# Binarised convolution with normalisation and residual, then a 3x3 involution

A Trainium2 kernel in raw Bass, and a series of changes to it. Each change is traced through the code, then its result is given.

Each tile holds two images' channels on 128 partitions, and five engine programs walk the same list `units`, where `COURSE`, `EARLY` and `PROLOGUE` say in which unit a step is issued. The scalar and vector engines normalise and binarise `xb`; the tensor engine runs the sign convolutions through `dw_diag` and the `pw` matrices into `dw_ps` and a three-slot ring `tap_ps`. The result is added back into `xb`, normalised again into `q`, and the vector engine multiplies nine tap planes per quarter into `prod`, or, for the ninth plane of some quarters, back into `tap_ps`. GpSimd adds the planes of every quarter but the last into `ob`, and the sync engine loads tiles, mirrors `q` and stores quarters. Cross-engine order is kept by semaphores; in the unit loops most awaited values are counted per tile, job, quarter or unit.

## The inputs

The reference program's inputs, by name, type and shape:

~~~text
x: float32 [32, 64, 56, 56]
L0_conv_dw_weight: float32 [64, 1, 3, 3]
L0_conv_prelu1_a: float32 [64]
L0_conv_bn1_gamma: float32 [64]
L0_conv_bn1_beta: float32 [64]
L0_conv_bn1_mean: float32 [64]
L0_conv_bn1_var: float32 [64]
L0_conv_pw_weight: float32 [64, 64]
L0_conv_prelu2_a: float32 [64]
L0_conv_bn2_gamma: float32 [64]
L0_conv_bn2_beta: float32 [64]
L0_conv_bn2_mean: float32 [64]
L0_conv_bn2_var: float32 [64]
L1_conv_W: float32 [576, 64]
L1_conv_b: float32 [576]
~~~

## The kernel

This version passes the check below. Parts that the changes do not touch are left out, as marked.

~~~python
from contextlib import ExitStack
import concourse.bass as bass
from concourse import mybir
F32 = mybir.dt.float32
BF16 = mybir.dt.bfloat16
FP16 = mybir.dt.float16
U32 = mybir.dt.uint32
ALU = mybir.AluOpType
ACT = mybir.ActivationFunctionType
AX = mybir.AxisListType
P = 128
RING = 4
X_RING = 3
EPS = 1e-5
def preact_involution_kernel(nc, x, dw, a1, gam1, bet1, mu1, var1, pw, a2, gam2, bet2, mu2, var2, W, b, out):
    B, C, H, WD = x.shape
    KK = 9
    NPIX = H * WD
    TILES = B * C // P
    ROWS = 7
    CH = ROWS * WD
    CHUNKS = H // ROWS
    QUARTERS = CHUNKS // 2
    QP = 2 * CH
    QR = 2 * ROWS
    HP, WP = H + 2, WD + 2
    UNITS = QUARTERS * KK
    SLOTS = 3
    JOBS = CHUNKS // 2
    N_GROUP = 2 * NPIX
    BUFS = 3
    PLANES = 9
    PAIR_K = KK - 1
# ... lines 34 to 36 left out
    with ExitStack() as ctx:
        def sb(name, shape, dt):
            return ctx.enter_context(nc.sbuf_tensor(name, shape, dt))
        def sem(name):
            return ctx.enter_context(nc.semaphore(name))
        xb = sb("xb", [P, X_RING, NPIX], F32)
        signs = sb("signs", [P, 2, HP, WP], BF16)
        q = sb("q", [P, 2, HP, WP], F32)
        mirror = sb("mirror", [P, 2, QUARTERS, ROWS, WP], F32)
        unused = sb("unused", [P, NPIX], BF16)
        ab = sb("ab", [P, 2, 2, 2, CH], BF16)
        prod = sb("prod", [P, BUFS, PLANES, QP], F32)
        ob = sb("ob", [P, 2, QP], F32)
        st = sb("st", [P, RING, 29], F32)
        prm_rows = sb("prm_rows", [10, P], F32)
        prm = sb("prm", [P, 10], F32)
        ident = sb("ident", [P, P], FP16)
        ident_bf = sb("ident_bf", [P, P], BF16)
        pw_k = sb("pw_k", [P, P], BF16)
        dw_diag = sb("dw_diag", [P, KK, P], BF16)
        pw_block = sb("pw_block", [P, P], BF16)
        pw_a = sb("pw_a", [P, P], BF16)
        pw_b = sb("pw_b", [P, P], BF16)
        ident_sg = sb("ident_sg", [P, P], BF16)
        pw_a_sg = sb("pw_a_sg", [P, P], BF16)
# ... lines 62 to 69 left out
        RAW = KK * C + C + 2 * KK
        raw = prod[:, 0, 0, 0:RAW]
        LARGE = KK * C + KK
# ... lines 73 to 75 left out
        tap_ps = ctx.enter_context(nc.psum_tensor("tap_ps", [P, SLOTS, 2, 512], F32))
        dw_ps = ctx.enter_context(nc.psum_tensor("dw_ps", [P, 2, 512], F32))
# ... lines 78 to 86 left out
        sums = sb("sums", [P, 2, JOBS], F32)
        scaled = sb("scaled", [P, JOBS], F32)
        squares = sb("squares", [P, JOBS], F32)
        scaled_squares = sb("scaled_squares", [P, JOBS], F32)
        def c_(n):
            return col[:, n:n + 1]
        def two(n):
            return col[:, n:n + 2]
        def p_(n):
            return prm[:, n:n + 1]
        signed_in, rows_in, w_in, prm_turned = sem("signed_in"), sem("rows_in"), sem("w_in"), sem("prm_turned")
        ident_ready, ident32_ready, pads_ready, half_ready = sem("ident_ready"), sem("ident32_ready"), sem("pads_ready"), sem("half_ready")
        rows_too = sem("rows_too")
        squared = sem("squared")
        x_first, sum0_half, signs_part = sem("x_first"), sem("sum0_half"), sem("signs_part")
        pool_set, dve_set, act_set = sem("pool_set"), sem("dve_set"), sem("act_set")
        var_eps_ready, rs_ready, signs_ready, signs_set = sem("var_eps_ready"), sem("rs_ready"), sem("signs_ready"), sem("signs_set")
        bias_ready, w_turned, pw_turned, k_ready, pwk_ready = sem("bias_ready"), sem("w_turned"), sem("pw_turned"), sem("k_ready"), sem("pwk_ready")
        consts_ready, w_copied = sem("consts_ready"), sem("w_copied")
        x_loaded = [sem(f"x_loaded{i}") for i in range(X_RING)]
        sum0_done, nm0_done, sq0_done, var0_done, r0_done = sem("sum0_done"), sem("nm0_done"), sem("sq0_done"), sem("var0_done"), sem("r0_done")
        signs_done, inv_z_done, ratio_done = sem("signs_done"), sem("inv_z_done"), sem("ratio_done")
        sum1_done, nm1_done, sq1_done, var1_done, r1_done = sem("sum1_done"), sem("nm1_done"), sem("sq1_done"), sem("var1_done"), sem("r1_done")
        shuffled = [sem(f"shuffled_{name}") for name in ("mean0", "var0", "mean1", "var1")]
        pow0_done, pow1_done, r0_step, r1_step = sem("pow0_done"), sem("pow1_done"), sem("r0_step"), sem("r1_step")
# ... lines 112 to 120 left out
        stored = [sem("stored0"), sem("stored1")]
        def wait(eng, s, value):
            if value > 0:
                eng.wait_ge(s, value)
        class Tile:
            def __init__(self, n):
                self.n, self.slot, self.x_slot, self.par = n, n % RING, n % X_RING, n % 2
                self.first, self.last = n == 0, n == TILES - 1
            def count(self, per, plus=0):
                return self.n * per + plus
            def rounds(self, per=16):
                return (self.n // X_RING + 1) * per
        def tiles(place, g, delay=0):
            for n in range(TILES):
                if UNITS * n + EARLY.get(n, {}).get(place, COURSE[place]) + delay == g:
                    yield Tile(n)
        def jobs(g, delay):
            for j in range(JOBS):
                for t in tiles(f"job{j}", g, delay):
                    yield t, j
        def quarters(g, delay):
            qq, rest = divmod(g - delay, KK)
            if not rest and 0 <= qq < TILES * QUARTERS:
                yield Tile(qq // QUARTERS), qq % QUARTERS
        def taps(g):
            if 0 <= g < TILES * UNITS:
                yield Tile(g // UNITS), g % UNITS
        units = range(-2 * UNITS - 4, TILES * UNITS + 2 * UNITS)
        def quarter(t, qq):
            return t.n * QUARTERS + qq
        def dve_sums(t):
            return t.n == 1
        def on_pool(g):
            return g % 2 == 1 and g < (TILES - 1) * QUARTERS
        def pooled(g):
            return sum(on_pool(n) for n in range(g + 1))
        def kept(g):
            return g + 1 - pooled(g)
        def planes(g):
            return [prod[:, g % BUFS, n, :] for n in range(PLANES)]
        def in_ring(t, j):
            return t.first and j % 2 == 1
        def dw_banks(t, j):
            return tap_ps[:, slots["dw", j][0], :, :] if in_ring(t, j) else dw_ps[:, :, :]
# ... lines 165 to 186 left out
        def rows3(ap):
            return ap.rearrange("p (a b) -> p a b", b=WD)
        def once(place, g):
            return PROLOGUE[place] == g
        def row(eng, n, v, landed=rows_in):
            eng.dma_start(prm_rows[n:n + 1, :].rearrange("o (s c) -> o s c", s=2),
                          v.rearrange("(o c) -> o c", o=1).unsqueeze(1).broadcast_to([1, 2, C])).then_inc(landed, 16)
        block = ctx.enter_context(nc.Block())
        @block.sync
        def _(sp):
            row(sp, 4, var1)
            sp.dma_start(dw_raw, dw.rearrange("c a i j -> c (a i j)").unsqueeze(0).broadcast_to([2, C, KK])).then_inc(signed_in, 16)
            sp.dma_start(pw_raw, pw.unsqueeze(0).broadcast_to([2, C, C])).then_inc(signed_in, 16)
            sp.dma_start(xb[:, 0, 0:NPIX // 2], x_t[0, :, 0:NPIX // 2]).then_inc(x_first, 16)
            sp.dma_start(xb[:, 0, NPIX // 2:NPIX], x_t[0, :, NPIX // 2:NPIX]).then_inc(x_loaded[0], 16)
            sp.dma_start(xb[:, 1, :], x_t[1]).then_inc(x_loaded[1], 16)
            sp.dma_start(w_raw.rearrange("p (k i) -> p k i", k=KK),
                         W.rearrange("(c k) i -> c k i", k=KK).unsqueeze(0).broadcast_to([2, C, KK, C])).then_inc(w_in, 16)
            sp.dma_start(b_raw, b.rearrange("(c k) -> c k", k=KK).unsqueeze(0).broadcast_to([2, C, KK])).then_inc(w_in, 16)
            for n in range(2, X_RING):
                sp.dma_start(xb[:, n, :], x_t[n]).then_inc(x_loaded[n], 16)
            def store(t, qq):
                if t.last and qq == QUARTERS - 1:
                    sp.wait_ge(last_summed, 2)
                else:
                    sp.wait_ge(summed, quarter(t, qq) + 1)
                sp.dma_start(out_t[t.n, :, qq * QP:(qq + 1) * QP],
                             ob[:, qq % 2, :]).then_inc(stored[qq % 2], 16)
            def mirror_half(t, half):
                wait(sp, q_done, t.count(2, half + 1))
                for side in range(2):
                    own, other = slice(side * C, side * C + C), slice(P - C - side * C, P - side * C)
                    of_quarters = q[other, t.par, 1:1 + H, :].rearrange("p (q s r) w -> p q s r w", s=2, r=ROWS)
                    sp.dma_start(mirror[own, t.par, 2 * half:2 * half + 2, :, :],
                                 of_quarters[:, 2 * half:2 * half + 2, side, :, :]).then_inc(mirrored[half], 16)
            def load(t):
                sp.wait_ge(q_done, t.count(2, 2 - 2 * X_RING))
                sp.dma_start(xb[:, t.x_slot, :], x_t[t.n]).then_inc(x_loaded[t.x_slot], 16)
            for g in units:
                for t, qq in quarters(g, OUT_DELAY + 1):
                    store(t, qq)
                for half in range(2):
                    for t in tiles(f"q{half}", g, 1):
                        if half == 0:
                            wait(sp, taps_ready, t.count(UNITS, -UNITS))
                        mirror_half(t, half)
                for t in tiles("load", g):
                    if t.n >= X_RING:
                        load(t)
            for s in stored:
                sp.wait_ge(s, 16 * 2 * TILES)
        @block.gpsimd
        def _(pool):
            pool.memset(ident_f32[:], 0.0).then_inc(pool_set, 1)
            pool.memset(ident[:], 0.0).then_inc(pool_set, 1)
            pool.memset(minus_half[:], -0.5).then_inc(pool_set, 1)
            pool.memset(pw_block[:], 0.0).then_inc(half_ready, 1)
            for n, v in ((0, a1), (7, bet2), (8, mu2)):
                row(pool, n, v, rows_too)
            pool.wait_ge(pool_set, 3)
            pool.affine_select(out=ident_f32[:], in_=ident_f32[:], compare_op=ALU.not_equal, fill=1.0, base=0,
                               pattern=[[-1, P]], channel_multiplier=1).then_inc(ident32_ready, 1)
            pool.affine_select(out=ident[:], in_=ident[:], compare_op=ALU.not_equal, fill=1.0, base=0,
# ... lines 250 to 253 left out
            def s_(t, n):
                return st[:, t.slot, n:n + 1]
            def rstd(t, shuf, own, other, var, var_done, power, pow_done):
                wait(pool, shuf, t.count(1, 1))
                pool.tensor_scalar(s_(t, var), s_(t, own), s_(t, other), EPS * N_GROUP, ALU.add, ALU.add).then_inc(var_done, 1)
                wait(pool, var_done, t.count(1, 1))
                pool.tensor_tensor(s_(t, power), s_(t, var), minus_half[:, 0:1], ALU.pow).then_inc(pow_done, 1)
            def rstd0(t):
                rstd(t, shuffled[1], SQ0, SHV0, VAR0, var0_done, RP0, pow0_done)
            def rstd1(t):
                rstd(t, shuffled[3], SQ1, SHV1, VARIANCE1, var1_done, RP1, pow1_done)
            def fold(t, qq):
                g = quarter(t, qq)
                wait(pool, prod_done, KK * g + 6)
                pool.dma_start(prod[:, g % BUFS, 3:6, :], prod[:, g % BUFS, 0:3, :], accum_op=ALU.add,
                               max_dma_last_dim=6 * QP).then_inc(folded[g % BUFS], 16)
            def add67(t, qq):
                g = quarter(t, qq)
                pr = planes(g)
                if on_pool(g):
                    pool.wait_ge(prod_done, KK * g + 8)
                    pool.tensor_tensor(pr[6], pr[6], pr[7], ALU.add).then_inc(summed67_first, 1)
                else:
                    pool.wait_ge(paired, kept(g))
                    pool.tensor_tensor(pr[6], pr[6], pr[7], ALU.add).then_inc(summed67, 1)
            def add68(t, qq):
                g = quarter(t, qq)
                pr = planes(g)
                if on_pool(g):
                    pool.wait_ge(summed67_first, pooled(g))
                    pool.wait_ge(mean_added, pooled(g))
                    pool.tensor_tensor(pr[6], pr[6], pr[8], ALU.add).then_inc(summed67, 1)
            def add45(t, qq):
                g = quarter(t, qq)
                pr = planes(g)
                pool.wait_ge(folded[g % BUFS], 16 * (g // BUFS + 1))
                pool.tensor_tensor(pr[4], pr[4], pr[5], ALU.add).then_inc(summed45, 1)
            def add36(t, qq):
                g = quarter(t, qq)
                pr = planes(g)
                pool.wait_ge(summed67, g + 1)
                pool.tensor_tensor(pr[3], pr[3], pr[6], ALU.add).then_inc(summed36, 1)
            def final(t, qq):
                g = quarter(t, qq)
                pr = planes(g)
                wait(pool, stored[qq % 2], t.count(16 * 2, 16 * (qq // 2)))
                pool.wait_ge(summed45, g + 1)
                pool.wait_ge(summed36, g + 1)
                pool.tensor_tensor(ob[:, qq % 2, :], pr[3], pr[4], ALU.add).then_inc(summed, 1)
            for g in units:
                for what, delay in ((fold, FOLD_DELAY), (add67, ADD67_DELAY), (add68, ADD68_DELAY), (add45, ADD45_DELAY),
                                    (add36, ADD36_DELAY), (final, OUT_DELAY)):
                    for t, qq in quarters(g, delay):
                        if not (t.last and qq == QUARTERS - 1):
                            what(t, qq)
                for t in tiles("rstd0", g):
                    rstd0(t)
                for t in tiles("rstd1", g):
                    rstd1(t)
        @block.tensor
        def _(pe):
            pe.wait_ge(ident32_ready, 1)
            pe.wait_ge(rows_in, 16 * 7)
            pe.wait_ge(rows_too, 16 * 3)
            pe.matmul(tap_ps[:, 0, 0, 0:10], prm_rows[:], ident_f32[0:10, 0:10], start=True, stop=True).then_inc(prm_turned, 1)
            pe.wait_ge(ident_ready, 1)
            pe.wait_ge(signs_ready, 3)
            pe.matmul(tap_ps[:, 2, 0, 0:P], pw_block[:], ident_bf[:], start=True, stop=True)
            pe.matmul(tap_ps[:, 2, 0, P:2 * P], pw_block[:], ident_sg[:], start=True, stop=True).then_inc(pw_turned, 1)
            def turn_w():
                pe.wait_ge(w_in, 16 * 2)
                pe.wait_ge(ab_done, JOBS)
                for k in range(KK):
                    for side in range(2):
                        own = slice(side * C, side * C + C)
                        last = pe.matmul(dw_ps[own, k // 8, (k % 8) * C:(k % 8) * C + C], w_raw[own, k * C:k * C + C],
                                         ident_f32[own, own], start=True, stop=True)
                last.then_inc(w_turned, 1)
            def wait_slot(kind, number):
                before = slots[kind, number][1]
# ... lines 334 to 361 left out
            def add_to_last(k):
                g = TILES * QUARTERS - 1
                pe.wait_ge(ab_done, TILES * JOBS)
                pe.wait_ge(prod_done, KK * g + k + 1)
                for half in range(2):
                    mm = pe.matmul(dw_ps[:, half, 0:CH], ident_f32[:], prod[:, g % BUFS, k, half * CH:half * CH + CH],
                                   start=(k == 0), stop=(k == PAIR_K - 3))
                if k == PAIR_K - 3:
                    mm.then_inc(last_added, 1)
            def depthwise(t, j, taps):
                if t.n < 2 and taps.start == 0:
                    pe.wait_ge(signs_part, j + 1 if t.first else 5 + j // 2)
                    if t.n == 1 and j == 0:
                        pe.wait_ge(w_copied, 1)
# ... lines 376 to 378 left out
                if taps.start == 0:
                    if in_ring(t, j):
                        wait_slot("dw", j)
                    else:
                        wait(pe, ab_done, j - 1 if t.first else t.count(JOBS, j))
                for k in taps:
                    dy, dx = divmod(k, 3)
# ... lines 386 to 410 left out
                mm.then_inc(pw_ready, 1)
            def add_h(t, j):
                slot = slots["job", t.count(JOBS, j)][0]
                pe.wait_ge(relu_done, t.count(JOBS, j + 1))
                for n, pw_n in enumerate((pw_a_sg, pw_b_sg)):
                    for chunk in range(2):
                        own = slice(chunk * C, chunk * C + C)
                        for image in range(2):
                            to = slice(image * C, image * C + C)
                            mm = pe.matmul(tap_ps[to, slot, chunk, 0:CH], pw_n[own, own], ab[own, j % 2, n, image, :],
                                           start=False, stop=(n == 1), skip_group_check=True)
                mm.then_inc(h_ready, 1)
            for g in units:
                if once("turn_w", g):
                    turn_w()
                for t, u in taps(g):
                    unit(t, u)
                    if t.last and u in ADD_TO_LAST:
                        for k in ADD_TO_LAST[u]:
                            add_to_last(k)
                for part in range(3):
                    for t, j in jobs(g, part):
                        depthwise(t, j, range(3 * part, 3 * part + 3))
                for t, j in jobs(g, PW_DELAY):
                    pointwise(t, j)
# ... lines 436 to 438 left out
        def _(act):
            def acts(o, i, f, **kw):
                return nc.scalar.activation(o, i, f, **kw)
# ... lines 442 to 444 left out
            act.wait_ge(half_ready, 1)
            acts(dws[:], dw_raw, ACT.Sign).then_inc(act_set, 1)
            acts(pw_block[0:C, 0:C], pw_raw[0:C, :], ACT.Sign)
            acts(pw_block[C:P, C:P], pw_raw[C:P, :], ACT.Sign).then_inc(signs_ready, 1)
            def s_(t, n):
                return st[:, t.slot, n:n + 1]
            junk = [None]
            def junk_free(done, value):
                if junk[0]:
                    act.wait_ge(*junk[0])
                junk[0] = done, value
            def conv_act(t, j):
                act.wait_ge(dw_ready, t.count(JOBS, j + 1))
                wait(act, h_ready, t.count(JOBS, j - 1))
                if t.first and j == 0:
                    act.wait_ge(signs_set, 1)
                banks = dw_banks(t, j)
                acts(ab[:, j % 2, 0, :, :], banks[:, :, 0:CH], ACT.Sign, scale=c_(A_SC), bias=c_(A_BI))
                acts(ab[:, j % 2, 1, :, :], banks[:, :, 0:CH], ACT.Sign, scale=c_(B_SC), bias=c_(B_BI)).then_inc(ab_done, 1)
            def relu_act(t, j):
                slot = slots["job", t.count(JOBS, j)][0]
                act.wait_ge(pw_ready, t.count(JOBS, j + 1))
                bank = tap_ps[:, slot, :, 0:CH]
                acts(bank, bank, ACT.Relu, scale=c_(NEG_D), bias=c_(NEG_DK)).then_inc(relu_done, 1)
            def sum0_first(t):
                for part, ready in ((SUM0, x_first), (SUM0_B, x_loaded[0])):
                    half = slice(part // SUM0_B * NPIX // 2, (part // SUM0_B + 1) * NPIX // 2)
                    act.wait_ge(ready, 16)
                    acts(unused[:, half], xb[:, 0, half], ACT.Copy, scale=-1.0 / N_GROUP, accum_out=s_(t, part)).then_inc(sum0_half, 1)
                act.wait_ge(sum0_half, 2)
                acts(s_(t, SUM0), s_(t, SUM0), ACT.Identity, bias=s_(t, SUM0_B)).then_inc(sum0_done, 1)
                junk[0] = sum0_half, 2
            def sum0(t):
                if t.first:
                    sum0_first(t)
                    return
                act.wait_ge(x_loaded[t.x_slot], t.rounds())
                junk_free(sum0_done, t.count(1, 1))
                acts(unused[:], xb[:, t.x_slot, :], ACT.Copy, scale=-1.0 / N_GROUP, accum_out=s_(t, SUM0)).then_inc(sum0_done, 1)
            def square0(t):
                junk_free(sq0_done, t.count(1, 1))
                acts(unused[:], xb[:, t.x_slot, :], ACT.Square, bias=s_(t, NM0), accum_out=s_(t, SQ0)).then_inc(sq0_done, 1)
            def sum1(t):
                act.wait_ge(x1_done, t.count(JOBS, JOBS))
                wait(act, sum1_done, t.count(1, 0))
                acts(scaled[:], sums[:, t.par, :], ACT.Identity, scale=s_(t, NEG_ZS), bias=s_(t, HALF_B),
                     accum_out=s_(t, SUM1)).then_inc(sum1_done, 1)
            def square1(t):
                act.wait_ge(shuffled[2], t.count(1, 1))
                acts(s_(t, NM1), s_(t, SUM1), ACT.Identity, bias=s_(t, SH1)).then_inc(nm1_done, 1)
                act.wait_ge(nm1_done, t.count(2, 1))
                acts(s_(t, CEN1), s_(t, ZB), ACT.Identity, bias=s_(t, NM1)).then_inc(nm1_done, 1)
                act.wait_ge(nm1_done, t.count(2, 2))
                junk_free(sq1_done, t.count(1, 1))
                acts(unused[:], xb[:, t.x_slot, :], ACT.Square, scale=s_(t, ZS), bias=s_(t, CEN1), accum_out=s_(t, SQ1)).then_inc(sq1_done, 1)
            def signs_second(a, z):
                acts(signs[:, 1, 1 + a:1 + z, 1:1 + WD], rows3(xb[:, 1, :])[:, a:z, :], ACT.Sign,
                     bias=s_(Tile(1), NM0)).then_inc(signs_part, 1)
            def sign0(t):
                if not dve_sums(t):
                    act.wait_ge(shuffled[0], t.count(1, 1))
                    acts(s_(t, NM0), s_(t, SUM0), ACT.Identity, bias=s_(t, SH0)).then_inc(nm0_done, 1)
                act.wait_ge(nm0_done, t.count(1, 1))
                if t.n == 1:
# ... lines 509 to 518 left out
            def scales0(t):
                act.wait_ge(pow0_done, t.count(1, 1))
                if t.first:
                    act.wait_ge(consts_ready, 1)
                acts(s_(t, R0), s_(t, RP0), ACT.Copy, scale=float(N_GROUP) ** 0.5)
                acts(s_(t, ZS), s_(t, RP0), ACT.Copy, scale=float(N_GROUP) ** 0.5, bias=1.0).then_inc(r0_step, 1)
                act.wait_ge(r0_step, t.count(1, 1))
                acts(s_(t, ZB), s_(t, NM0), ACT.Identity, scale=s_(t, R0), bias=c_(Z_BI))
                acts(s_(t, NEG_ZS), s_(t, ZS), ACT.Copy, scale=-1.0 / N_GROUP).then_inc(r0_done, 1)
                act.wait_ge(r0_done, t.count(1, 1))
                acts(s_(t, HALF_B), s_(t, ZB), ACT.Copy, scale=-0.5 / JOBS)
            def q_pass(t):
                if t.first:
                    act.wait_ge(pads_ready, 8)
                    act.wait_ge(bias_ready, 1)
                act.wait_ge(pow1_done, t.count(1, 1))
                acts(s_(t, QS), s_(t, RP1), ACT.Copy, scale=float(N_GROUP) ** 0.5).then_inc(r1_step, 1)
                acts(s_(t, MEAN1), s_(t, NM1), ACT.Copy, scale=-1.0)
                act.wait_ge(r1_step, t.count(1, 1))
                acts(s_(t, QS_ZS), s_(t, QS), ACT.Copy, scale=s_(t, ZS))
                acts(s_(t, QB), s_(t, CEN1), ACT.Copy, scale=s_(t, QS)).then_inc(r1_done, 1)
                act.wait_ge(r1_done, t.count(1, 1))
                wait(act, prod_done, t.count(UNITS, -UNITS))
            def q_half(t, half):
                a, z = half * H // 2, (half + 1) * H // 2
                acts(q[:, t.par, 1 + a:1 + z, 1:1 + WD], rows3(xb[:, t.x_slot, :])[:, a:z, :], ACT.Identity,
                     scale=s_(t, QS_ZS), bias=s_(t, QB)).then_inc(q_done, 1)
            def centre_bias(t):
                act.wait_ge(inverse_done, t.count(1, 1))
                acts(s_(t, B4), s_(t, INV1), ACT.Identity, bias=bias[:, 4:5]).then_inc(b4_done, 1)
            def add_mean(t, qq):
                g = quarter(t, qq)
                if on_pool(g):
                    act.wait_ge(prod_done, KK * (g + 1))
                    acts(prod[:, g % BUFS, 8, :], prod[:, g % BUFS, 8, :], ACT.Identity, bias=s_(t, MEAN1)).then_inc(mean_added, 1)
            for g in units:
                for t, qq in quarters(g, MEAN_DELAY):
# ... lines 556 to 573 left out
        def _(dve):
            v = nc.vector
            steps = [0]
            def then(ins):
                steps[0] += 1
                ins.then_inc(dve_set, 1)
                dve.wait_ge(dve_set, steps[0])
            def s_(t, n):
                return st[:, t.slot, n:n + 1]
            PAIR = [i ^ 1 for i in range(32)]
            def shuffle(t, ready, own, other, shuf):
                wait(dve, ready, t.count(1, 1))
                v.stream_shuffle(s_(t, other), s_(t, own), PAIR).then_inc(shuf, 1)
            def mean0(t):
                shuffle(t, sum0_done, SUM0, SH0, shuffled[0])
            def sum0(t):
                dve.wait_ge(x_loaded[t.x_slot], t.rounds())
                v.tensor_scalar(centred, xb[:, t.x_slot, :], -1.0 / N_GROUP, None, ALU.mult, ALU.add,
                                accum_out=s_(t, SUM0)).then_inc(sum0_done, 1)
            def square_piece(t, n):
                piece = centred[:, n * QP:(n + 1) * QP]
                then(v.tensor_scalar(piece, xb[:, t.x_slot, n * QP:(n + 1) * QP], s_(t, NM0), None, ALU.add))
                v.scalar_tensor_tensor(piece, piece, 1.0, piece, ALU.mult, ALU.mult,
                                       accum_out=squares[:, n:n + 1]).then_inc(squared, 1)
            def square0(t):
                dve.wait_ge(squared, JOBS)
                v.tensor_scalar(scaled_squares[:], squares[:], 1.0, None, ALU.mult, ALU.add,
                                accum_out=s_(t, SQ0)).then_inc(sq0_done, 1)
            def nm0(t):
                dve.wait_ge(shuffled[0], t.count(1, 1))
                v.tensor_scalar(s_(t, NM0), s_(t, SUM0), s_(t, SH0), None, ALU.add).then_inc(nm0_done, 1)
                dve.wait_ge(nm0_done, t.count(1, 1))
            def var0(t):
                shuffle(t, sq0_done, SQ0, SHV0, shuffled[1])
            def mean1(t):
                shuffle(t, sum1_done, SUM1, SH1, shuffled[2])
            def var1(t):
                shuffle(t, sq1_done, SQ1, SHV1, shuffled[3])
            for edge in (signs, q):
                for line in (0, HP - 1):
                    v.memset(edge[:, :, line, :], 0.0).then_inc(pads_ready, 1)
                    v.memset(edge[:, :, 1:HP - 1, line], 0.0).then_inc(pads_ready, 1)
            dve.wait_ge(prm_turned, 1)
            then(v.tensor_copy(prm[:], tap_ps[:, 0, 0, 0:10]))
            v.tensor_scalar(c_(VE1), p_(VAR1), EPS, None, ALU.add)
            v.tensor_scalar(c_(VE2), p_(VAR2), EPS, None, ALU.add).then_inc(var_eps_ready, 1)
            dve.wait_ge(ident_ready, 1)
            then(v.tensor_scalar(c_(SGD), p_(A2), 1.0, -2.0, ALU.is_gt, ALU.mult))
            then(v.tensor_scalar(c_(SGD), c_(SGD), 1.0, None, ALU.add))
            v.tensor_scalar(ident_sg[:], ident[:], c_(SGD), None, ALU.mult).then_inc(signs_ready, 1)
            v.tensor_copy(ident_bf[:], ident[:]).then_inc(signs_ready, 1)
            dve.wait_ge(act_set, 1)
            for k in range(KK):
                v.tensor_scalar(dw_diag[:, k, :], ident[:], dws[:, k:k + 1], None, ALU.mult)
            mean0(Tile(0))
            dve.wait_ge(rs_ready, 1)
            for g, be, mu, rs, s, t in ((GAM1, BET1, MU1, RS1, S1, T1), (GAM2, BET2, MU2, RS2, S2, T2)):
                then(v.tensor_tensor(c_(s), p_(g), c_(rs), ALU.mult))
                then(v.tensor_tensor(c_(TMP), c_(s), p_(mu), ALU.mult))
                then(v.tensor_tensor(c_(t), p_(be), c_(TMP), ALU.subtract))
            then(v.tensor_tensor(c_(SA), c_(S1), p_(A1), ALU.mult))
            then(v.tensor_scalar(c_(SG), c_(S1), 0.0, 2.0, ALU.is_ge, ALU.mult))
            then(v.tensor_scalar(c_(SG), c_(SG), -1.0, None, ALU.add))
            then(v.tensor_scalar(c_(NTAU), c_(SA), 0.0, -2.0, ALU.is_ge, ALU.mult))
            then(v.tensor_scalar(c_(NTAU), c_(NTAU), 1.0, None, ALU.add))
            then(v.tensor_tensor(two(A_SC), two(S1), two(SG), ALU.mult))
            then(v.tensor_scalar(two(A_BI), two(SG), c_(T1), None, ALU.mult))
# ... lines 641 to 666 left out
            then(v.tensor_tensor(c_(TMP), c_(NEG_K), c_(S2), ALU.mult))
            v.tensor_tensor(c_(Z_BI), c_(T2), c_(TMP), ALU.add).then_inc(consts_ready, 1)
            dve.wait_ge(consts_ready, 1)
            def copy_w():
                dve.wait_ge(w_turned, 1)
                v.tensor_copy(w_t[:, 0:8, :].rearrange("p k c -> p (k c)"), dw_ps[:, 0, :])
                v.tensor_copy(w_t[:, 8, :], dw_ps[:, 1, 0:C]).then_inc(w_copied, 1)
            def inv_z(t):
                dve.wait_ge(r0_step, t.count(1, 1))
                v.reciprocal(s_(t, INVZ), s_(t, ZS)).then_inc(inv_z_done, 1)
            def ratio(t):
                dve.wait_ge(inv_z_done, t.count(1, 1))
                v.tensor_scalar(s_(t, RATIO), s_(t, INVZ), c_(S2_SG), None, ALU.mult).then_inc(ratio_done, 1)
            def x1_sum(t, j):
                if j == 0:
                    dve.wait_ge(ratio_done, t.count(1, 1))
                dve.wait_ge(h_ready, t.count(JOBS, j + 1))
                xj = xb[:, t.x_slot, j * QP:(j + 1) * QP].rearrange("p (a n) -> p a n", a=2)
                slot = slots["job", t.count(JOBS, j)][0]
                v.scalar_tensor_tensor(xj, tap_ps[:, slot, :, 0:CH], s_(t, RATIO), xj, ALU.mult, ALU.add,
                                       accum_out=sums[:, t.par, j:j + 1]).then_inc(x1_done, 1)
            def centre_bias(t):
                wait(dve, r1_step, t.count(1, 1))
                v.reciprocal(s_(t, INV1), s_(t, QS)).then_inc(inverse_done, 1)
            def product(t, u):
# ... lines 692 to 698 left out
                if k == 0:
                    wait(dve, folded[g % BUFS], 16 * (g // BUFS))
                if k == 3:
                    wait(dve, summed, g - BUFS + 1)
                dve.wait_ge(taps_ready, t.count(UNITS, u + 1))
                r = qq * QR + dy
                psum = tap_ps[:, slots["tap", t.count(UNITS, u)][0], :, 0:CH]
                place = psum if k == PAIR_K and not on_pool(g) else prod[:, g % BUFS, k, :].rearrange("p (j n) -> p j n", j=2)
                v.scalar_tensor_tensor(
                    place.rearrange("p j (a b) -> p j a b", b=WD),
                    psum.rearrange("p j (a b) -> p j a b", b=WD),
                    s_(t, B4) if k == 4 else bias[:, k:k + 1],
                    q[:, t.par, r:r + QR, dx:dx + WD].rearrange("p (j a) b -> p j a b", j=2),
                    ALU.add, ALU.mult).then_inc(prod_done, 1)
            def pair(t, qq):
                g = quarter(t, qq)
                if on_pool(g):
                    return
                dve.wait_ge(prod_done, KK * (g + 1))
                into = prod[:, g % BUFS, 7, :].rearrange("p (j n) -> p j n", j=2)
                v.scalar_tensor_tensor(into, tap_ps[:, slots["tap", KK * g + PAIR_K][0], :, 0:CH], s_(t, MEAN1), into,
                                       ALU.add, ALU.add).then_inc(paired, 1)
            def last_quarter(t):
                ob_n, g = (QUARTERS - 1) % 2, quarter(t, QUARTERS - 1)
                two_banks = dw_ps[:, :, 0:CH]
                six, seven = (prod[:, g % BUFS, k, :].rearrange("p (j n) -> p j n", j=2) for k in (6, 7))
                dve.wait_ge(last_added, 1)
                v.scalar_tensor_tensor(two_banks, two_banks, 0.0, six, ALU.add, ALU.add).then_inc(last_summed, 1)
                dve.wait_ge(last_summed, 1)
                dve.wait_ge(paired, kept(g))
                dve.wait_ge(stored[ob_n], t.count(16 * 2, 16))
                v.scalar_tensor_tensor(ob[:, ob_n, :].rearrange("p (j n) -> p j n", j=2), two_banks, 0.0, seven,
                                       ALU.add, ALU.add).then_inc(last_summed, 1)
            for g in units:
                if once("bias", g):
                    dve.wait_ge(w_in, 16 * 2)
                    v.tensor_copy(bias[:], b_raw).then_inc(bias_ready, 1)
                if once("copy_w", g):
                    copy_w()
                for t, j in jobs(g, X1_DELAY):
                    x1_sum(t, j)
                for n in range(JOBS):
                    if once(f"square_{n}", g):
# ... lines 742 to 752 left out
                    for t in tiles(place, g):
                        if not (dve_sums(t) and what is mean0):
                            what(t)
            last_quarter(Tile(TILES - 1))
COURSE = {
    'load': -115,
 'sum0': -74,
 'mean0': -73,
 'sign0': -71,
 'square0': -67,
 'var0': -63,
 'rstd0': -62,
 'scales0': -58,
 'inv_z': -57,
 'ratio': -55,
 'job0': -53,
 'job1': -46,
 'job2': -32,
 'job3': -25,
 'sum1': -16,
 'mean1': -16,
 'square1': -14,
 'var1': -11,
 'rstd1': -12,
 'q0': -10,
 'q1': -9,
 'inverse': -9,
}
EARLY = {
    0: {'sum0': -70,
     'mean0': -100,
     'sign0': -68,
     'square0': -64,
     'var0': -66,
     'rstd0': -66,
     'scales0': -62,
     'inv_z': -61,
     'ratio': -61,
     'job0': -65,
     'job1': -62,
     'job2': -59,
     'job3': -56,
     'sum1': -48,
     'mean1': -48,
     'square1': -47,
     'var1': -45,
     'rstd1': -49,
     'q0': -44,
     'q1': -44,
     'inverse': -44},
 1: {'sum0': -96,
     'mean0': -95,
     'sign0': -79,
     'square0': -80,
     'var0': -80,
     'rstd0': -80,
     'scales0': -78,
     'inv_z': -33,
     'ratio': -33,
     'job0': -35,
     'job1': -29,
     'job2': -24,
     'job3': -18,
     'sum1': -10,
     'mean1': -10,
     'square1': -9,
     'var1': -8,
     'rstd1': -8,
     'q0': -8,
     'q1': -7,
     'inverse': -5},
 2: {'sum0': -60,
     'mean0': -59,
     'sign0': -56,
     'square0': -54,
     'var0': -52,
     'rstd0': -51,
     'scales0': -50,
     'inv_z': -46,
     'ratio': -45,
     'job0': -43,
     'job1': -38,
     'job2': -33,
     'job3': -28},
}
PROLOGUE = {
    "bias": -50, "turn_w": -46, "copy_w": -45, "signs_rest": -43, "square_0": -56, "square_1": -53, "square_2": -50, "square_3": -47,
}
AB_DELAY = 2
RELU_DELAY = 6
ADD_TO_LAST = {30: (0,), 31: (1,), 32: (2,), 35: (3, 4, 5)}
PW_DELAY = 5
ADD_H_DELAY = 7
X1_DELAY = 8
FOLD_DELAY = 6
ADD67_DELAY = 12
ADD68_DELAY = 15
MEAN_DELAY = 9
ADD45_DELAY = 17
ADD36_DELAY = 20
OUT_DELAY = 25
_INS = ["x", "L0_conv_dw_weight", "L0_conv_prelu1_a", "L0_conv_bn1_gamma", "L0_conv_bn1_beta", "L0_conv_bn1_mean",
        "L0_conv_bn1_var", "L0_conv_pw_weight", "L0_conv_prelu2_a", "L0_conv_bn2_gamma", "L0_conv_bn2_beta",
        "L0_conv_bn2_mean", "L0_conv_bn2_var", "L1_conv_W", "L1_conv_b"]
def kernel(**inputs):
    import numpy as _np
    import concourse.bacc as _bacc
    from concourse import mybir as _mybir
    from concourse.bass_utils import run_bass_kernel_spmd as _run
    nc = _bacc.Bacc("TRN2", target_bir_lowering=False, num_devices=1)
    arrays, args = {}, []
    for name in _INS:
        a = _np.ascontiguousarray(inputs[name])
        arrays[f"in_{name}_dram"] = a
        args.append(nc.dram_tensor(f"in_{name}_dram", a.shape, _mybir.dt.from_np(a.dtype), kind="ExternalInput").ap())
    shape = inputs["x"].shape
    args.append(nc.dram_tensor("out_0_dram", shape, _mybir.dt.from_np(_np.dtype("float32")), kind="ExternalOutput").ap())
# ... lines 870 to 873 left out
~~~

## The check

Each version is built for the chip and then run in the instruction-level simulator with its race detector on. The run must end, and the outputs must be finite and agree with the reference within bounds. A version can fail by a data race (a PSUM bank conflict among them), a semaphore race, a deadlock, NaN or inf, wrong values, a read of memory that it has not written, or a refusal by the build. The simulator fills memory that was never written with NaN and refuses most reads of bytes that still belong to an earlier tile.

## Change 1, to the kernel above

~~~diff
--- before.py
+++ after.py
@@ -96,7 +96,7 @@
             return prm[:, n:n + 1]
         signed_in, rows_in, w_in, prm_turned = sem("signed_in"), sem("rows_in"), sem("w_in"), sem("prm_turned")
         ident_ready, ident32_ready, pads_ready, half_ready = sem("ident_ready"), sem("ident32_ready"), sem("pads_ready"), sem("half_ready")
-        rows_too = sem("rows_too")
+        rows_too, diag_ready = sem("rows_too"), sem("diag_ready")
         squared = sem("squared")
         x_first, sum0_half, signs_part = sem("x_first"), sem("sum0_half"), sem("signs_part")
         pool_set, dve_set, act_set = sem("pool_set"), sem("dve_set"), sem("act_set")
@@ -623,9 +623,9 @@
             v.tensor_scalar(ident_sg[:], ident[:], c_(SGD), None, ALU.mult).then_inc(signs_ready, 1)
             v.tensor_copy(ident_bf[:], ident[:]).then_inc(signs_ready, 1)
             dve.wait_ge(act_set, 1)
+            mean0(Tile(0))
             for k in range(KK):
                 v.tensor_scalar(dw_diag[:, k, :], ident[:], dws[:, k:k + 1], None, ALU.mult)
-            mean0(Tile(0))
             dve.wait_ge(rs_ready, 1)
             for g, be, mu, rs, s, t in ((GAM1, BET1, MU1, RS1, S1, T1), (GAM2, BET2, MU2, RS2, S2, T2)):
                 then(v.tensor_tensor(c_(s), p_(g), c_(rs), ALU.mult))
~~~

The change moves `mean0(Tile(0))` ahead of the vector engine's loop that writes `dw_diag`, and declares a semaphore `diag_ready`. Two things are to be checked: whether `mean0`'s wait on `sum0_done` is met without any work that the vector engine issues after it, and whether a semaphore chain still orders all nine `dw_diag` writes before the matmuls of `depthwise` that read them.

`mean0(Tile(0))` waits for `sum0_done` at 1. `sum0_first` raises it on the scalar engine after `x_first`, `x_loaded[0]` and `sum0_half`; the two load semaphores come from sync-engine DMAs issued without a wait. The nine `dw_diag` writes that the shuffle now passes carry no `then_inc`, so nothing waited on them and the move closes no circle.

Tile 0's signs hang on that shuffle: `sign0` waits for `shuffled[0]` and forms `NM0`, and `depthwise` opens job 0 with `pe.wait_ge(signs_part, j + 1 if t.first else 5 + j // 2)`, a wait for 1. On the vector engine's in-order queue, `shuffled[0]` vouches for what stands ahead of the shuffle. That used to include all nine diagonal writes; now they stand behind it.

`pe.wait_ge(signs_ready, 3)` counts two vector increments, both ahead of the `act_set` wait and so ahead of the loop. `diag_ready` is only declared: the diff neither raises nor awaits it. Job 0's first matmul reads `dw_diag[:, 0, :]` with no semaphore between it and the write.

Verdict: it fails with a data race.

Result: the version failed with a data race.

~~~text
RaceCondition: Single-core race (core 0)
READ(dw_diag) without proper synchronization with prior op WRITE(dw_diag) which is DVE instruction #17, but this READ is only synchronized with DVE instructions through #16.
Prior Instruction I-9011 : DVE TensorScalarPtr out=[dt.bfloat16@dw_diag_set:[[1152, 128], [1, 128]]] in=[dt.float16@ident_set:[[128, 128], [1, 128]], dt.float32@dws_set:[[9, 128], [1, 1]]] op0=AluOpType.mult reverse0=False op1=AluOpType.bypass reverse1=False apply_transpose=False is_tensor_scalar_addr=False is_scalar_tensor_tensor=False is_tensor_tensor_scan=False negate_second_output=False 
[cut]
~~~

## Change 2, to the kernel above

~~~diff
--- before.py
+++ after.py
@@ -800,15 +800,15 @@
      'q0': -44,
      'q1': -44,
      'inverse': -44},
- 1: {'sum0': -96,
-     'mean0': -95,
-     'sign0': -79,
-     'square0': -80,
-     'var0': -80,
-     'rstd0': -80,
+ 1: {'sum0': -101,
+     'mean0': -100,
+     'sign0': -84,
+     'square0': -82,
+     'var0': -82,
+     'rstd0': -82,
      'scales0': -78,
      'inv_z': -33,
-     'ratio': -33,
+     'ratio': -30,
      'job0': -35,
      'job1': -29,
      'job2': -24,
~~~

The change moves tile 1's `sum0`, `mean0`, `sign0`, `square0`, `var0` and `rstd0` to earlier units and its `ratio` three units later. Two things are to be checked: whether tile 1's `square0` on the vector engine still comes after all four `square_piece` calls whose `squared` increments it awaits, and whether `ratio` is still issued before the `x1_sum` that waits on `ratio_done`.

With four jobs a tile, `UNITS` is 36, so tile 1's steps stand at 36 plus their entry: `sum0` at -65, `square0`, `var0` and `rstd0` at -46. `PROLOGUE` puts the four `square_piece` calls at -56, -53, -50 and -47, each ending in `.then_inc(squared, 1)`. All four are queued on the vector engine one unit or more ahead of `dve.wait_ge(squared, JOBS)`, and `sum0` is now nine units ahead of the first. `sign0` moves to -48 on the scalar engine and awaits `nm0_done` at 2; `square_piece` reads the same `NM0`, so the vector engine's `nm0` has to be issued before -56.

`square0` and `var0` shared unit -44 and now share -46, so their order inside the unit is the same. On GpSimd, tile 0's `rstd1` at -49 stands ahead of tile 1's `rstd0` and waits for the vector engine's `var1` at -45. At -46 the vector engine waits on `squared` and `sq0_done`, its own increments for tile 1, so it reaches -45.

`inv_z` stays at unit 3 and `ratio` moves to 6. `job0` is at 1, and `X1_DELAY` puts the first `x1_sum` at 9. Its wait for `ratio_done` at 2 is fed by an instruction three units ahead on the same queue.

Verdict: it passes the check.

Result: the version passed the check.

## Change 3, to the kernel above

~~~diff
--- before.py
+++ after.py
@@ -96,7 +96,7 @@
             return prm[:, n:n + 1]
         signed_in, rows_in, w_in, prm_turned = sem("signed_in"), sem("rows_in"), sem("w_in"), sem("prm_turned")
         ident_ready, ident32_ready, pads_ready, half_ready = sem("ident_ready"), sem("ident32_ready"), sem("pads_ready"), sem("half_ready")
-        rows_too = sem("rows_too")
+        rows_too, diag_ready = sem("rows_too"), sem("diag_ready")
         squared = sem("squared")
         x_first, sum0_half, signs_part = sem("x_first"), sem("sum0_half"), sem("signs_part")
         pool_set, dve_set, act_set = sem("pool_set"), sem("dve_set"), sem("act_set")
@@ -420,6 +420,7 @@
                             mm = pe.matmul(tap_ps[to, slot, chunk, 0:CH], pw_n[own, own], ab[own, j % 2, n, image, :],
                                            start=False, stop=(n == 1), skip_group_check=True)
                 mm.then_inc(h_ready, 1)
+            pe.wait_ge(diag_ready, 1)
             for g in units:
                 if once("turn_w", g):
                     turn_w()
@@ -623,9 +624,10 @@
             v.tensor_scalar(ident_sg[:], ident[:], c_(SGD), None, ALU.mult).then_inc(signs_ready, 1)
             v.tensor_copy(ident_bf[:], ident[:]).then_inc(signs_ready, 1)
             dve.wait_ge(act_set, 1)
+            mean0(Tile(0))
             for k in range(KK):
-                v.tensor_scalar(dw_diag[:, k, :], ident[:], dws[:, k:k + 1], None, ALU.mult)
-            mean0(Tile(0))
+                last = v.tensor_scalar(dw_diag[:, k, :], ident[:], dws[:, k:k + 1], None, ALU.mult)
+            last.then_inc(diag_ready, 1)
             dve.wait_ge(rs_ready, 1)
             for g, be, mu, rs, s, t in ((GAM1, BET1, MU1, RS1, S1, T1), (GAM2, BET2, MU2, RS2, S2, T2)):
                 then(v.tensor_tensor(c_(s), p_(g), c_(rs), ALU.mult))
~~~

The change moves `mean0(Tile(0))` ahead of the `dw_diag` loop, increments `diag_ready` on the loop's last write, and makes the tensor engine wait for it before its unit loop. Two things are to be checked: whether that one increment covers all nine `dw_diag` writes, and whether the vector engine reaches it without needing tensor-engine work placed after `pe.wait_ge(diag_ready, 1)`.

`last` holds the loop's ninth call, and `last.then_inc(diag_ready, 1)` fires when that instruction completes. By the Trainium skill's page "PSUM — Partial Sum Buffer", the vector engine's queue is strict FIFO, and the nine equal writes go through its one pipe in turn, so the ninth completion stands behind the other eight. One increment covers `dw_diag` for k from 0 to 8, and `pe.wait_ge(diag_ready, 1)` precedes every `depthwise`.

Before that increment the vector engine waits for `prm_turned`, its own `dve_set`, `ident_ready`, `act_set` and `sum0_done`. `prm_turned` comes from the tensor engine's first matmul, printed ahead of the new wait. `act_set` follows the scalar engine's `Sign` into `dws`. `sum0_done` comes from `sum0_first`, which awaits `x_first`, `x_loaded[0]` and `sum0_half`.

In the other direction, the tensor engine reaches its new wait through `signs_ready` at 3, whose two vector increments precede the loop. Its first `depthwise`, at unit -65, awaits `signs_part`, which itself follows tile 0's mean. No step needed for `diag_ready` lies behind the wait.

Verdict: it passes the check.

Result: the version passed the check.

## Change 4, on top of change 2

~~~diff
--- before.py
+++ after.py
@@ -46,7 +46,7 @@
         unused = sb("unused", [P, NPIX], BF16)
         ab = sb("ab", [P, 2, 2, 2, CH], BF16)
         prod = sb("prod", [P, BUFS, PLANES, QP], F32)
-        ob = sb("ob", [P, 2, QP], F32)
+        ob = sb("ob", [P, QUARTERS, QP], F32)
         st = sb("st", [P, RING, 29], F32)
         prm_rows = sb("prm_rows", [10, P], F32)
         prm = sb("prm", [P, 10], F32)
@@ -96,7 +96,7 @@
             return prm[:, n:n + 1]
         signed_in, rows_in, w_in, prm_turned = sem("signed_in"), sem("rows_in"), sem("w_in"), sem("prm_turned")
         ident_ready, ident32_ready, pads_ready, half_ready = sem("ident_ready"), sem("ident32_ready"), sem("pads_ready"), sem("half_ready")
-        rows_too = sem("rows_too")
+        rows_too, diag_ready = sem("rows_too"), sem("diag_ready")
         squared = sem("squared")
         x_first, sum0_half, signs_part = sem("x_first"), sem("sum0_half"), sem("signs_part")
         pool_set, dve_set, act_set = sem("pool_set"), sem("dve_set"), sem("act_set")
@@ -206,12 +206,16 @@
             for n in range(2, X_RING):
                 sp.dma_start(xb[:, n, :], x_t[n]).then_inc(x_loaded[n], 16)
             def store(t, qq):
+                alone = t.last and qq >= 2
+                if not alone and qq % 2 == 0:
+                    return
                 if t.last and qq == QUARTERS - 1:
                     sp.wait_ge(last_summed, 2)
                 else:
                     sp.wait_ge(summed, quarter(t, qq) + 1)
-                sp.dma_start(out_t[t.n, :, qq * QP:(qq + 1) * QP],
-                             ob[:, qq % 2, :]).then_inc(stored[qq % 2], 16)
+                first = qq if alone else qq - 1
+                sp.dma_start(out_t[t.n, :, first * QP:(qq + 1) * QP].rearrange("p (q n) -> p q n", n=QP),
+                             ob[:, first:qq + 1, :]).then_inc(stored[qq // 2], 16)
             def mirror_half(t, half):
                 wait(sp, q_done, t.count(2, half + 1))
                 for side in range(2):
@@ -296,10 +300,10 @@
             def final(t, qq):
                 g = quarter(t, qq)
                 pr = planes(g)
-                wait(pool, stored[qq % 2], t.count(16 * 2, 16 * (qq // 2)))
+                wait(pool, stored[qq // 2], t.count(16))
                 pool.wait_ge(summed45, g + 1)
                 pool.wait_ge(summed36, g + 1)
-                pool.tensor_tensor(ob[:, qq % 2, :], pr[3], pr[4], ALU.add).then_inc(summed, 1)
+                pool.tensor_tensor(ob[:, qq, :], pr[3], pr[4], ALU.add).then_inc(summed, 1)
             for g in units:
                 for what, delay in ((fold, FOLD_DELAY), (add67, ADD67_DELAY), (add68, ADD68_DELAY), (add45, ADD45_DELAY),
                                     (add36, ADD36_DELAY), (final, OUT_DELAY)):
@@ -420,6 +424,7 @@
                             mm = pe.matmul(tap_ps[to, slot, chunk, 0:CH], pw_n[own, own], ab[own, j % 2, n, image, :],
                                            start=False, stop=(n == 1), skip_group_check=True)
                 mm.then_inc(h_ready, 1)
+            pe.wait_ge(diag_ready, 1)
             for g in units:
                 if once("turn_w", g):
                     turn_w()
@@ -623,9 +628,10 @@
             v.tensor_scalar(ident_sg[:], ident[:], c_(SGD), None, ALU.mult).then_inc(signs_ready, 1)
             v.tensor_copy(ident_bf[:], ident[:]).then_inc(signs_ready, 1)
             dve.wait_ge(act_set, 1)
+            mean0(Tile(0))
             for k in range(KK):
-                v.tensor_scalar(dw_diag[:, k, :], ident[:], dws[:, k:k + 1], None, ALU.mult)
-            mean0(Tile(0))
+                last = v.tensor_scalar(dw_diag[:, k, :], ident[:], dws[:, k:k + 1], None, ALU.mult)
+            last.then_inc(diag_ready, 1)
             dve.wait_ge(rs_ready, 1)
             for g, be, mu, rs, s, t in ((GAM1, BET1, MU1, RS1, S1, T1), (GAM2, BET2, MU2, RS2, S2, T2)):
                 then(v.tensor_tensor(c_(s), p_(g), c_(rs), ALU.mult))
@@ -726,7 +732,7 @@
                 v.scalar_tensor_tensor(two_banks, two_banks, 0.0, six, ALU.add, ALU.add).then_inc(last_summed, 1)
                 dve.wait_ge(last_summed, 1)
                 dve.wait_ge(paired, kept(g))
-                dve.wait_ge(stored[ob_n], t.count(16 * 2, 16))
+                dve.wait_ge(stored[1], t.count(16))
                 v.scalar_tensor_tensor(ob[:, ob_n, :].rearrange("p (j n) -> p j n", j=2), two_banks, 0.0, seven,
                                        ALU.add, ALU.add).then_inc(last_summed, 1)
             for g in units:
@@ -762,7 +768,7 @@
  'square0': -67,
  'var0': -63,
  'rstd0': -62,
- 'scales0': -58,
+ 'scales0': -61,
  'inv_z': -57,
  'ratio': -55,
  'job0': -53,
@@ -774,7 +780,7 @@
  'square1': -14,
  'var1': -11,
  'rstd1': -12,
- 'q0': -10,
+ 'q0': -11,
  'q1': -9,
  'inverse': -9,
 }
@@ -782,14 +788,14 @@
     0: {'sum0': -70,
      'mean0': -100,
      'sign0': -68,
-     'square0': -64,
+     'square0': -67,
      'var0': -66,
      'rstd0': -66,
      'scales0': -62,
-     'inv_z': -61,
-     'ratio': -61,
+     'inv_z': -60,
+     'ratio': -60,
      'job0': -65,
-     'job1': -62,
+     'job1': -64,
      'job2': -59,
      'job3': -56,
      'sum1': -48,
@@ -823,20 +829,27 @@
      'inverse': -5},
  2: {'sum0': -60,
      'mean0': -59,
-     'sign0': -56,
+     'sign0': -58,
      'square0': -54,
      'var0': -52,
      'rstd0': -51,
      'scales0': -50,
      'inv_z': -46,
      'ratio': -45,
-     'job0': -43,
-     'job1': -38,
-     'job2': -33,
-     'job3': -28},
+     'job0': -42,
+     'job1': -37,
+     'job2': -31,
+     'job3': -24},
 }
 PROLOGUE = {
-    "bias": -50, "turn_w": -46, "copy_w": -45, "signs_rest": -43, "square_0": -56, "square_1": -53, "square_2": -50, "square_3": -47,
+    'bias': -50,
+ 'turn_w': -46,
+ 'copy_w': -45,
+ 'signs_rest': -43,
+ 'square_0': -56,
+ 'square_1': -53,
+ 'square_2': -50,
+ 'square_3': -47,
 }
 AB_DELAY = 2
 RELU_DELAY = 6
@@ -847,7 +860,7 @@
 FOLD_DELAY = 6
 ADD67_DELAY = 12
 ADD68_DELAY = 15
-MEAN_DELAY = 9
+MEAN_DELAY = 11
 ADD45_DELAY = 17
 ADD36_DELAY = 20
 OUT_DELAY = 25
~~~

The change gives `ob` one plane per quarter, stores quarters mostly in pairs, adds a `diag_ready` handshake with `mean0(Tile(0))` moved earlier, and retimes several steps. Two things are to be checked: whether `last_quarter` writes the `ob` plane that the last `store` reads, and whether `stored[0]` and `stored[1]` each reach the `16 * 2 * TILES` that the sync engine finally awaits.

`QUARTERS` is 4, and `final` now writes `ob[:, qq, :]`, planes 0 to 3. `last_quarter` still takes `ob_n` as `(QUARTERS - 1) % 2`, which is 1, so it writes plane 1. In the last tile, `store` with `qq` 1 reads `ob[:, 0:2, :]` and brings `stored[0]` to 16 * TILES. Ahead of its write `last_quarter` has `dve.wait_ge(stored[1], t.count(16))`, which counts the earlier tiles' second pairs. It says nothing of the DMA reading planes 0 and 1, so the write to plane 1 races with that read.

The last `store` sends plane 3, which `final` skips in the last tile, so it would send the previous tile's values. The counts fail as well: `stored[0]` gets one DMA per tile, 16 * TILES in all, and `stored[1]` gets 16 * (TILES + 1). Neither reaches `16 * 2 * TILES`, so the sync engine would wait for ever.

Both of these come later. The last `store` awaits `last_summed` at 2, which the racing write itself supplies, and the closing waits follow that store.

Verdict: it fails with a data race.

Result: the version failed with a data race.

~~~text
RaceCondition: Single-core race (core 0)
WRITE(ob) without proper synchronization with prior op READ(ob) that updates stored0 to 256, but this WRITE only waited on stored0 >= 240. The prior op is SDMA packets on HWDGE queue of SP (qSPDynamicHW) engines 0,1,2,3,4,5,6,7,8,9,10,11,12,13,14,15 (#116 on engine 0).
Prior Instruction I-258 :  SP DMACopy wait:S[summed]>=62 out=[dt.float32@out_0_dram_set+6021120:[[3136, 128], [1, 1568]]] in=[dt.float32@ob_set:[[3136, 128], [1, 1568]]] queue=qSPDynamicHW mode=Copy oob_is_err=True cce_op=AluOpType.bypass single_packet=False ant_dge_precooked=True  update:S[stored0]+=16
[cut]
~~~
